# Reordering the attention, value-mix and result-store steps of a five-engine software pipeline, with a two-deep transposed-probability buffer

A Trainium2 kernel in raw Bass, reviewed for correctness before it was run.

## The reference

~~~python
import numpy as np
import jax
import jax.numpy as jnp
def _softmax(x, axis=-1):
    return jax.nn.softmax(x, axis=axis)
def _gelu(x):
    return jax.nn.gelu(x, approximate=True)
def _silu(x):
    return jax.nn.silu(x)
def _sigmoid(x):
    return jax.nn.sigmoid(x)
def _layernorm(x, axis=-1, eps=1e-05):
    m = jnp.mean(x, axis=axis, keepdims=True)
    v = jnp.var(x, axis=axis, keepdims=True)
    return (x - m) / jnp.sqrt(v + eps)
def _scatter_add(tgt, idx, src, axis=0):
    return tgt.at[idx].add(src)
def _segment_sum(src, seg, n):
    return jax.ops.segment_sum(src, seg, n)
kernel_name = 'mk_metaformer_d1_conv_nchw128_r2_b13d08'
def setup_inputs(seed: int=0):
    np.random.seed(seed)
    _w = jnp.asarray
    def _rec_inputs():
        import jax
        import jax.numpy as jnp
        _gk = jax.random.key(seed)
        x = -0.000125 + 0.9999 * jax.random.normal(jax.random.fold_in(_gk, 1), (4, 64, 128, 128), jnp.float32)
        return x
    x = _rec_inputs()
    def _L0_conv_setup():
        import jax, jax.numpy as jnp
        import numpy as np
        WS = 8
        HEADS = 4
        def _rel_pos_index(ws):
            coords = np.stack(np.meshgrid(np.arange(ws), np.arange(ws), indexing='ij'))
            flat = coords.reshape(2, -1)
            rel = flat[:, :, None] - flat[:, None, :]
            rel = rel.transpose(1, 2, 0).astype(np.int64)
            rel[:, :, 0] += ws - 1
            rel[:, :, 1] += ws - 1
            rel[:, :, 0] *= 2 * ws - 1
            return rel.sum(-1)
        _REL_IDX = jnp.asarray(_rel_pos_index(WS))
        key = jax.random.key(seed)
        ks = jax.random.split(key, 8)
        dim = 64
        return {'x': jax.random.normal(ks[0], (4, dim, 128, 128), jnp.float32), 'Wq': jax.random.normal(ks[1], (dim, dim), jnp.float32) * 0.02, 'bq': jax.random.normal(ks[2], (dim,), jnp.float32) * 0.02, 'Wkv': jax.random.normal(ks[3], (dim, 2 * dim), jnp.float32) * 0.02, 'bkv': jax.random.normal(ks[4], (2 * dim,), jnp.float32) * 0.02, 'rel_bias': jax.random.normal(ks[5], ((2 * WS - 1) ** 2, HEADS), jnp.float32) * 0.02, 'Wproj': jax.random.normal(ks[6], (dim, dim), jnp.float32) * 0.02, 'bproj': jax.random.normal(ks[7], (dim,), jnp.float32) * 0.02}
    _L0_conv_all = _L0_conv_setup()
    _L0_conv_in = {k: v for k, v in _L0_conv_all.items() if k in ('Wq', 'bq', 'Wkv', 'bkv', 'rel_bias', 'Wproj', 'bproj')}
    del _L0_conv_all
    def _L0_ffn_setup():
        import jax, jax.numpy as jnp
        import numpy as np
        B, N, D, C, E, K = (8, 4096, 64, 64, 8, 2)
        key = jax.random.key(seed)
        k0, k1, k2 = jax.random.split(key, 3)
        x = jax.random.normal(k0, (B, N, D), dtype=jnp.float32)
        router_w = jax.random.normal(k1, (D, E), dtype=jnp.float32) * 0.05
        router_b = jnp.zeros((E,), dtype=jnp.float32)
        expert_w = jax.random.normal(k2, (E, D, C), dtype=jnp.float32) * (1.0 / np.sqrt(D))
        expert_b = jnp.zeros((E, C), dtype=jnp.float32)
        return {'x': x, 'router_w': router_w, 'router_b': router_b, 'expert_w': expert_w, 'expert_b': expert_b}
    _L0_ffn_all = _L0_ffn_setup()
    _L0_ffn_in = {k: v for k, v in _L0_ffn_all.items() if k in ('router_w', 'router_b', 'expert_w', 'expert_b')}
    del _L0_ffn_all
    return {'x': x, 'L0_conv_Wq': _L0_conv_in['Wq'], 'L0_conv_bq': _L0_conv_in['bq'], 'L0_conv_Wkv': _L0_conv_in['Wkv'], 'L0_conv_bkv': _L0_conv_in['bkv'], 'L0_conv_rel_bias': _L0_conv_in['rel_bias'], 'L0_conv_Wproj': _L0_conv_in['Wproj'], 'L0_conv_bproj': _L0_conv_in['bproj'], 'L0_ffn_router_w': _L0_ffn_in['router_w'], 'L0_ffn_router_b': _L0_ffn_in['router_b'], 'L0_ffn_expert_w': _L0_ffn_in['expert_w'], 'L0_ffn_expert_b': _L0_ffn_in['expert_b']}
def reference(x, L0_conv_Wq, L0_conv_bq, L0_conv_Wkv, L0_conv_bkv, L0_conv_rel_bias, L0_conv_Wproj, L0_conv_bproj, L0_ffn_router_w, L0_ffn_router_b, L0_ffn_expert_w, L0_ffn_expert_b):
    import jax
    import jax.numpy as jnp
    def _L0_conv_ref(x, Wq, bq, Wkv, bkv, rel_bias, Wproj, bproj):
        import jax, jax.numpy as jnp
        import numpy as np
        WS = 8
        HEADS = 4
        def _rel_pos_index(ws):
            coords = np.stack(np.meshgrid(np.arange(ws), np.arange(ws), indexing='ij'))
            flat = coords.reshape(2, -1)
            rel = flat[:, :, None] - flat[:, None, :]
            rel = rel.transpose(1, 2, 0).astype(np.int64)
            rel[:, :, 0] += ws - 1
            rel[:, :, 1] += ws - 1
            rel[:, :, 0] *= 2 * ws - 1
            return rel.sum(-1)
        _REL_IDX = jnp.asarray(_rel_pos_index(WS))
        B, C, H, W = x.shape
        ws, nh = (WS, HEADS)
        N = ws * ws
        dh = C // nh
        xw = x.reshape(B, H // ws, ws, W // ws, ws, C)
        xw = xw.transpose(0, 1, 3, 2, 4, 5).reshape(-1, N, C)
        B_ = xw.shape[0]
        q = (xw @ Wq + bq).reshape(B_, N, nh, dh).transpose(0, 2, 1, 3)
        kv = (xw @ Wkv + bkv).reshape(B_, N, 2, nh, dh).transpose(2, 0, 3, 1, 4)
        k, v = (kv[0], kv[1])
        scale = dh ** (-0.5)
        attn = jnp.einsum('bhnd,bhmd->bhnm', q * scale, k)
        bias = rel_bias[_REL_IDX.reshape(-1)].reshape(N, N, nh).transpose(2, 0, 1)
        attn = jax.nn.softmax(attn + bias[None], axis=-1)
        out = jnp.einsum('bhnm,bhmd->bhnd', attn, v)
        out = out.transpose(0, 2, 1, 3).reshape(B_, N, C)
        out = out @ Wproj + bproj
        out = out.reshape(B, H // ws, W // ws, ws, ws, C)
        out = out.transpose(0, 1, 3, 2, 4, 5).reshape(B, H, W, C)
        return out.transpose(0, 3, 1, 2)
    def _L0_ffn_ref(x, router_w, router_b, expert_w, expert_b):
        import jax, jax.numpy as jnp
        import numpy as np
        B, N, D, C, E, K = (8, 4096, 64, 64, 8, 2)
        router_probs = jax.nn.softmax(x @ router_w + router_b, axis=-1)
        top_p, top_i = jax.lax.top_k(router_probs, K)
        top_p = top_p / jnp.sum(top_p, axis=-1, keepdims=True)
        expert_out = jnp.einsum('bnd,edc->bnec', x, expert_w) + expert_b
        gathered = jnp.take_along_axis(expert_out, top_i[..., None], axis=2)
        return jnp.einsum('bnk,bnkc->bnc', top_p, gathered)
    def _gn(v, G=32, eps=1e-05):
        B_, C_, H_, W_ = v.shape
        g = v.reshape(B_, G, C_ // G, H_, W_)
        m = jnp.mean(g, axis=(2, 3, 4), keepdims=True)
        s = jnp.var(g, axis=(2, 3, 4), keepdims=True)
        return ((g - m) / jnp.sqrt(s + eps)).reshape(v.shape)
    def _ln_c(v, eps=1e-06):
        m = jnp.mean(v, axis=1, keepdims=True)
        s = jnp.var(v, axis=1, keepdims=True)
        return (v - m) / jnp.sqrt(s + eps)
    def _ln_t(v, eps=1e-05):
        m = jnp.mean(v, axis=-1, keepdims=True)
        s = jnp.var(v, axis=-1, keepdims=True)
        return (v - m) / jnp.sqrt(s + eps)
    def _to_tokens(v):
        B_, C_, H_, W_ = v.shape
        return v.reshape(B_, C_, H_ * W_).transpose(0, 2, 1)
    def _from_tokens(t, like):
        B_, C_, H_, W_ = like.shape
        return t.transpose(0, 2, 1).reshape(B_, C_, H_, W_)
    x = x + _L0_conv_ref(_ln_c(x), L0_conv_Wq, L0_conv_bq, L0_conv_Wkv, L0_conv_bkv, L0_conv_rel_bias, L0_conv_Wproj, L0_conv_bproj)
    t = _to_tokens(x)
    t = t + _L0_ffn_ref(_ln_t(t), L0_ffn_router_w, L0_ffn_router_b, L0_ffn_expert_w, L0_ffn_expert_b)
    x = _from_tokens(t, x)
    return x
_drawn_inputs = setup_inputs
def setup_inputs(seed=0):
    import zlib
    import numpy as np
    out = dict(_drawn_inputs(seed))
    spreads = {'L0_ffn_router_b': (0.0, 0.1), 'L0_ffn_expert_b': (0.0, 0.1)}
    factors = {'L0_conv_Wq': 31.734, 'L0_conv_bq': 197.63, 'L0_conv_rel_bias': 46.251}
    for name, (base, spread) in spreads.items():
        noise = np.random.default_rng([zlib.crc32(name.encode()), seed]).standard_normal(out[name].shape)
        drawn = base * np.exp(spread * noise) if base else spread * noise
        out[name] = jnp.asarray(drawn.astype(out[name].dtype))
    for name, factor in factors.items():
        out[name] = (out[name] * factor).astype(out[name].dtype)
    return out
~~~

## The kernel before

This version passed the check below.

Parts that the change does not touch are left out, as marked.

~~~python
from collections import namedtuple
from contextlib import ExitStack
import numpy as np
import concourse.bass as bass
from concourse import mybir
F32 = mybir.dt.float32
BF16 = mybir.dt.bfloat16
ALU = mybir.AluOpType
ACT = mybir.ActivationFunctionType
AX = mybir.AxisListType
BATCH, C, H, W = 4, 64, 128, 128
P = 128
HEADS, DH = 4, 16
WS = 8
NTOK = WS * WS
STRIPS = C // 4
PAIRS = 8
UNITS = PAIRS // 2
BANK = 512
EXPERTS = 8
MIXES = EXPERTS
ON_POOL = (2, 6)
ON_DVE = tuple(u for u in range(MIXES) if u not in ON_POOL)
TG = 4
ROWS = 8
GROUPS = C // 4
RING = 4
SQUARES, PLANES, SCALES = range(3)
CHUNK = 32
PARTS = 3
GATE_PARTS = (0, 0, 0, 1, 1, 1, 2, 2)
BIAS_PARTS = (0, 1, 2, 0, 1, 2, 0, 1)
STAGES = ("project", "attend", "output", "route", "mix")
LN_C_EPS, LN_T_EPS = 1e-6, 1e-5
Work = namedtuple("Work", "batch take sums step", defaults=(None, None, None, None))
class Sem:
    def __init__(self, sem, per=1, primed=0):
# ... lines 38 to 40 left out
def build(nc, x, wqkv, qkvb, kmask, kbias, wproj, wrout, brout, wexp, bexp, bmask, relb, ident, sel, rank, bproj, out):
    ctx = ExitStack()
    with ctx:
        def sb(name, shape, dt=F32):
            return ctx.enter_context(nc.sbuf_tensor(name, shape, dt))
        def sem(name, per=1, primed=0):
            s = Sem(ctx.enter_context(nc.semaphore(name)), per, primed)
# ... lines 48 to 55 left out
        w_proj = sb("w_proj", [P, 2, C])
        b_proj = sb("b_proj", [P, C])
        w_rout = sb("w_rout", [P, ROUT])
        b_rout = sb("b_rout", [P, 1])
        w_exp = sb("w_exp", [P, MIXES // 2, C])
        b_exp = sb("b_exp", [P, P])
        b_exp_part = sb("b_exp_part", [P, PARTS, P], BF16)
        b_mask = sb("b_mask", [P, PARTS])
        b_exp_all = sb("b_exp_all", [P, P], BF16)
        rel = sb("rel", [P, HEADS * 2 * NTOK])
        idn = sb("idn", [P, P])
        idn16 = sb("idn16", [P, P], BF16)
        gate_sel = sb("gate_sel", [P, MIXES, P])
        gate_sel16 = sb("gate_sel16", [P, MIXES, P], BF16)
        e_rank = sb("e_rank", [P, ROWS, EXPERTS])
        mhalf = sb("mhalf", [P, H])
        x_in = sb("x_in", [P, RING, 4, W])
        xt = sb("xt", [P, 2 * C, H])
        x_sq = sb("x_sq", [P, 2, 4, H])
        plane_sum = sb("plane_sum", [P, 4, H])
        sums2 = sb("sums2", [P, H, GROUPS // 2])
        st = sb("st", [P, 5, H])
        rstd = sb("rstd", [P, 2, H])
        m_rstd = sb("m_rstd", [P, 2, H])
        xn = sb("xn", [P, 4, H])
        q_t = sb("q_t", [P, 2, PAIRS, NTOK])
        k_m = sb("k_m", [P, 2, PAIRS, 2, NTOK])
        v_t = sb("v_t", [P, UNITS, 2, NTOK])
        v_bd = sb("v_bd", [P, 2, UNITS, 2, HEADS, 2 * DH])
        ones_bd = sb("ones_bd", [P, 2 * DH])
        prob = sb("prob", [P, UNITS, HEADS, 2, NTOK])
        mx = sb("mx", [P, UNITS, 2 * HEADS])
        prob_t = sb("prob_t", [P, UNITS, HEADS, P])
        sum_b = sb("sum_b", [P, BANK])
        r_in = sb("r_in", [P, CHUNK])
        r_out = sb("r_out", [P, CHUNK])
        r_b = sb("r_b", [P, BANK])
        o_t = sb("o_t", [P, ROWS, W // 2])
        x_b = sb("x_b", [P, ROWS, C])
        x2 = sb("x2", [P, 2, ROWS, C])
        ln = sb("ln", [P, 4, ROWS])
        xc = sb("xc", [P, ROWS, C])
        xc2 = sb("xc2", [P, ROWS, C + 1])
        t_n = sb("t_n", [P, ROWS, C])
        t_rout = sb("t_rout", [P, BANK])
        l_t = sb("l_t", [P, P])
        t_t = sb("t_t", [P, 2, 2, BANK])
        first_hot = sb("first_hot", [P, ROWS, EXPERTS])
        rs = sb("rs", [P, 6, ROWS])
        g3 = sb("g3", [P, 4, len(GATE_PARTS), 2 * EXPERTS], BF16)
        g_t = sb("g_t", [P, BANK], BF16)
        t_g = sb("t_g", [P, TG, BANK])
        g_copy = sb("g_copy", [P, 2, BANK])
        y_out = sb("y_out", [P, 4, W])
        FIRST_SQ = (x_sq, prob[:, 0:2].rearrange("p i h n k -> p (i h n k)").rearrange("p (m c h) -> p m c h", m=2, c=4))
        B_S = ctx.enter_context(nc.psum_tensor("bank_s", [P, 2, BANK], F32))
        B_T, B_O, B_E, B_P, B_G, B_Y = (
            ctx.enter_context(nc.psum_tensor(f"bank_{n}", [P, BANK], F32)) for n in "toepgy")
        S_S = B_S[:, :, :].rearrange("p g (i e n k) -> p g i e n k", i=2, e=2, n=2)
        B_GATE = (B_G, B_P)
        idn_loaded = ctx.enter_context(nc.semaphore("idn_loaded"))
        loads = ctx.enter_context(nc.semaphore("weights_loaded"))
        x_loaded = [Sem(ctx.enter_context(nc.semaphore(f"x_loaded{r}"))) for r in range(RING)]
        passed = ctx.enter_context(nc.semaphore("passed"))
        stored = ctx.enter_context(nc.semaphore("stored"))
# ... lines 121 to 144 left out
        mx_ready = sem("mx_ready", 2)
        s_shifted = sem("s_shifted", UNITS)
        p_ready = sem("p_ready", UNITS)
        pt_done = sem("pt_done", UNITS)
        pt_ready = sem("pt_ready", UNITS)
# ... lines 150 to 182 left out
        recip_rows = nc.dram_tensor("recip_rows", [2 * HEADS, BANK], F32).ap()
# ... lines 184 to 186 left out
        ALL_LOADED = 16 * len(consts)
        block = ctx.enter_context(nc.Block())
        def planned(j):
# ... lines 190 to 196 left out
            return Work()
        def pipeline(eng, slot, take, sum_up, means):
            on = STAGES
            for t in range(GROUPS // RING):
# ... lines 201 to 216 left out
        def _(sp):
# ... lines 218 to 233 left out
            def spread_reciprocals(g):
                sp.wait_ge(recip_ready.sem, recip_ready.at(g, 1))
                sp.dma_start(recip_rows.rearrange("a (c x) -> (a c) x", x=CHUNK), r_out[:, :]).then_inc(recip_kept.sem, 16)
                sp.wait_ge(recip_kept.sem, recip_kept.at(g, 16))
                sp.dma_start(r_b[:, :], recip_rows.unsqueeze(1).broadcast_to([2 * HEADS, DH, BANK])
                             ).then_inc(recip_spread.sem, 16)
            def spread_tokens(g, p):
                sp.wait_ge(tt_ready.sem, tt_ready.at(g, 1))
                for a in range(2):
                    for copy in range(2):
                        sp.dma_start(t_t[C * copy:C * copy + C, p, a, :], t_rout[C * a:C * a + C, :]
                                     ).then_inc(t_spread.sem, 16)
            def store(g):
                sp.wait_ge(y_ready.sem, y_ready.at(g, 1))
                for a in range(2):
                    dst = out[bass.ds(g // STRIPS, 1), :, bass.ds((g % STRIPS) * ROWS + 4 * a, 4), :]
                    sp.dma_start(dst.rearrange("o c k w -> (o c) k w"), y_out[C * a:C * a + C]).then_inc(stored, 16)
            def slot(j, p, work, on):
                projecting, attending, outputting, routing_on, mixing = stages(on)
                if outputting:
                    cut_sums(j - 1)
                if outputting:
                    spread_reciprocals(j - 1)
                if routing_on:
                    if outputting:
                        sp.wait_ge(recip_spread.sem, recip_spread.at(j - 1, 16))
                    spread_tokens(j - 2, p)
                if work.take:
                    t, r = work.take
                    load(work.batch * GROUPS + t * RING + RING, 2 * r, 2)
                if mixing:
                    store(j - 3)
            for t in range(1, GROUPS // RING):
                load(t * RING, 0, RING)
            for dst, src in consts:
                sp.dma_start(dst[tuple(slice(None) for _ in dst.shape)], src).then_inc(loads, 16)
            load(GROUPS, 0, RING)
            pipeline(sp, slot, lambda batch, t, r: None, lambda batch: None, lambda batch: None)
            sp.wait_ge(stored, BATCH * STRIPS * 32 + 1)
        @block.tensor
        def _(pe):
            mm, tr = nc.tensor.matmul, nc.tensor.transpose
            pe.wait_ge(idn_loaded, 16)
            def take(batch, t, r, m, g=None):
                n = 2 * r + m
                dst = B_T if g is not None or m == 0 else B_S[:, 0, :]
                pe.wait_ge(x_loaded[n].sem, (batch * (GROUPS // RING) + t + 1) * 16)
                if g is None:
                    pe.wait_ge(xt_ready.sem, xt_ready.at(t * RING, max(n - 1, 0)))
                else:
                    pe.wait_ge(pt_ready.sem, pt_ready.at(g, 2 * m + 1))
                for c in range(4):
                    last = tr(dst[:, c * H:(c + 1) * H], x_in[:, n, c, :], idn[:, :])
                last.then_inc(x_turned.sem, 1)
            def project(g, parts):
                if parts == QUERIES:
                    pe.wait_ge(k_ready.sem, k_ready.at(g, 2))
                    pe.wait_ge(v_ready.sem, v_ready.at(g, 1))
                else:
                    pe.wait_ge(xn_ready.sem, xn_ready.at(g, 2))
                    if not (isinstance(g, int) and g == 0):
                        pe.wait_ge(s_biased.sem, s_biased.at(g))
                pe.sem_inc(passed, 1)
                for i in parts:
                    for n in range(2):
                        for ab in range(2):
                            for half in range(2):
                                rows = slice(C * half, C * half + C)
                                src = xn[rows, :, :].rearrange("p c (hh n ab i l) -> p n ab i (c hh) l", hh=2, n=2, ab=2, l=4)
                                dst = B_S[C * ab:C * ab + C, half, 256 * (i == 2):256 * (i == 2) + 256]
                                dst = dst.rearrange("p (i n a l) -> p n i a l" if i == 2 else "p (n i a l) -> p n i a l",
                                                    n=2, i=UNITS, l=4)
                                last = mm(dst[:, n], w_qkv[rows, i, :], src[:, n, ab], start=True, stop=True,
                                          skip_group_check=True)
                last.then_inc(qkv_done.sem, 1)
            def turn_values(g, attending):
                pe.wait_ge(v_ready.sem, v_ready.at(g, 1))
                if attending:
                    pe.wait_ge(pt_ready.sem, pt_ready.at(g - 1, 4))
                for i in range(UNITS):
                    last = tr(B_T[:, i * P:(i + 1) * P], v_t[:, i, :, :].rearrange("p n t -> p (n t)"), idn[:, :])
                last.then_inc(vrow_done.sem, 1)
            def scores(g, p, pair):
                if pair == 0:
                    pe.wait_ge(q_ready.sem, q_ready.at(g, 1))
                    pe.wait_ge(k_ready.sem, k_ready.at(g, 2))
                if not (isinstance(g, int) and g == 0 and pair == 0):
                    pe.wait_ge(s_biased.sem, s_biased.at(g, pair))
                for i in range(2):
                    for n in range(2):
                        for b in range(2):
                            for hp in range(2):
                                rows = slice(C * b + 2 * DH * hp, C * b + 2 * DH * hp + 2 * DH)
                                w = UNITS * n + 2 * pair + i
                                last = mm(S_S[C * b:C * b + C, hp, i, :, n, :], q_t[rows, p, w, :], k_m[rows, p, w, :, :],
                                          start=True, stop=True, skip_group_check=True)
                last.then_inc(s_done.sem, 1)
            def turn_probs(g, i, work):
                pe.wait_ge(p_ready.sem, p_ready.at(g, i + 1))
                if i == 0:
                    pe.wait_ge(vbd_ready.sem, vbd_ready.at(g, 2))
                elif i in (1, 3) and work.take:
                    t, r = work.take
                    pe.wait_ge(xt_ready.sem, xt_ready.at(work.batch * GROUPS + t * RING, 2 * r + i // 2 + 1))
                else:
                    pe.wait_ge(pt_ready.sem, pt_ready.at(g, i))
                for h in range(HEADS):
                    last = tr(B_T[:, h * P:(h + 1) * P], prob[:, i, h].rearrange("p n k -> p (n k)"), idn[:, :])
                last.then_inc(pt_done.sem, 1)
            def values(g, p):
                pe.wait_ge(pt_ready.sem, pt_ready.at(g, 4))
                pe.wait_ge(vbd_ready.sem, vbd_ready.at(g, 2))
                pe.wait_ge(x2_ready.sem, x2_ready.at(g))
                for i in range(UNITS):
                    for b in range(2):
                        at = (UNITS * b + i) * NTOK
                        for h in range(HEADS):
                            rows = slice(2 * DH * h, 2 * DH * h + 2 * DH)
                            last = mm(B_O[rows, at:at + NTOK], v_bd[:, p, i, b, h, :],
                                      prob_t[:, i, h, b * NTOK:(b + 1) * NTOK], start=True, stop=True,
                                      skip_group_check=True)
                last.then_inc(o_done.sem, 1)
            def prob_sums(g):
                if not (isinstance(g, int) and g == 0):
                    pe.wait_ge(sum_copied.sem, sum_copied.at(g))
                if not (isinstance(g, int) and g < 2):
                    pe.wait_ge(tg_dve.sem, tg_dve.at(g - 2))
                for i in range(UNITS):
                    for h in range(HEADS):
                        rows = slice(2 * DH * h, 2 * DH * h + 2 * DH)
                        dst = B_P[rows, :].rearrange("p (b i q) -> p b i q", b=2, i=UNITS)[:, :, i, :]
                        last = mm(dst, ones_bd[:, :], prob_t[:, i, h, :].rearrange("p (b q) -> p b q", b=2),
                                  start=True, stop=True, skip_group_check=True)
                last.then_inc(sum_done.sem, 1)
            def project_out(g):
                pe.wait_ge(ot_ready.sem, ot_ready.at(g, 1))
                for r in range(ROWS):
                    at = (2 * (r % 4) + r // 4) * C
                    for n in range(2):
                        last = mm(B_O[C * n:C * n + C, at:at + C], o_t[:, r, :], w_proj[:, n, :],
                                  start=True, stop=True, skip_group_check=True)
                last.then_inc(proj_done.sem, 1)
            def turn_tokens(g):
                pe.wait_ge(t_ready.sem, t_ready.at(g, 1))
                if not (isinstance(g, int) and g == 0):
                    pe.wait_ge(route.sem, route.at(g))
                for k in range(4):
                    src = t_n[:, 2 * k:2 * k + 2, :].rearrange("p a c -> p (a c)")
                    last = tr(B_E[:, k * P:(k + 1) * P], src, idn[:, :])
                last.then_inc(tt_done.sem, 1)
            def logits(g):
                pe.wait_ge(tt_ready.sem, tt_ready.at(g, 1))
                for k in range(4):
                    last = mm(B_E[ROUT * k:ROUT * k + ROUT, 0:P], w_rout[:, :], t_rout[:, k * P:(k + 1) * P],
                              start=True, stop=True, skip_group_check=True)
                last.then_inc(rout_done.sem, 1)
            def turn_logits(g):
                pe.wait_ge(rout_ready.sem, rout_ready.at(g, 1))
                tr(B_E[:, 0:P], l_t[:, :], idn[:, :]).then_inc(logits_done.sem, 1)
            def turn_gates(g):
# ... lines 394 to 396 left out
                for k in range(4):
                    last = tr(gt16[:, k * P:(k + 1) * P], g3[:, k].rearrange("p a e -> p (a e)"), idn16[:, :])
                last.then_inc(gt_done.sem, 1)
            def residual(g, p):
                pe.wait_ge(y_ready.sem, y_ready.at(g))
                for k in range(4):
                    src = x2[:, p, 2 * k:2 * k + 2, :].rearrange("p a c -> p (a c)")
                    mm(B_Y[:, k * P:(k + 1) * P], src, idn[:, :], is_transpose=True, start=(k == 0), stop=False,
                       skip_group_check=True)
            def expert_biases(g):
                pe.wait_ge(gt_ready.sem, gt_ready.at(g, 1))
                mm(B_Y[:, :], b_exp_all[:, :], g_t[:, :], start=False, stop=False, skip_group_check=True)
            def gates(g, u):
                if u == 1:
                    pe.wait_ge(sum_copied.sem, sum_copied.at(min(g + 2, LAST) if isinstance(g, int) else g + 2, 1))
                elif u and u - 2 in ON_POOL:
                    pe.wait_ge(g_copied.sem, g_copied.at(g, ON_POOL.index(u - 2) + 1))
                elif u:
                    pe.wait_ge(tg_dve.sem, tg_dve.at(g, ON_DVE.index(u - 2) + 1))
                mm(B_GATE[u % 2][:, :], gate_sel16[:, u, :], g_t[:, :], start=True, stop=True
                   ).then_inc(gate_done[u % 2].sem, 1)
            def experts(g, pair):
# ... lines 419 to 422 left out
                    else:
                        pe.wait_ge(tg_dve.sem, tg_dve.at(g, ON_DVE.index(u) + 1))
                for a in range(2):
                    mm(B_Y[C * a:C * a + C, :], w_exp[:, pair, :], t_g[:, (2 * pair + a) % TG, :], start=False,
                       stop=(pair == MIXES // 2 - 1), skip_group_check=True).then_inc(y_done.sem, 1)
            def slot(j, p, work, on):
                projecting, attending, outputting, routing_on, mixing = stages(on)
                if isinstance(j, int) and j == 0:
                    pe.wait_ge(set_dve.sem, SET_DVE)
                if attending:
                    scores(j, p, 1)
                if outputting:
                    values(j - 1, 1 - p)
                    prob_sums(j - 1)
                if projecting:
                    project(j + 1, KEYS_VALUES)
                if attending:
                    turn_probs(j, 0, work)
                if mixing:
                    residual(j - 3, 1 - p)
                    turn_gates(j - 3)
                if work.take:
                    take(work.batch, *work.take, 0, j)
                elif attending:
                    turn_probs(j, 1, work)
                if routing_on:
                    turn_tokens(j - 2)
                if mixing:
                    expert_biases(j - 3)
                    gates(j - 3, 0)
                    gates(j - 3, 1)
                if routing_on:
                    logits(j - 2)
                if attending and work.take:
                    turn_probs(j, 1, work)
                if mixing:
                    gates(j - 3, 2)
                if routing_on:
                    turn_logits(j - 2)
                if mixing:
                    gates(j - 3, 3)
                if projecting:
                    project(j + 1, QUERIES)
                if mixing:
                    experts(j - 3, 0)
                if attending:
                    turn_probs(j, 2, work)
                if mixing:
                    gates(j - 3, 4)
                if projecting:
                    scores(j + 1, 1 - p, 0)
                if work.take:
                    take(work.batch, *work.take, 1, j)
                if mixing:
                    experts(j - 3, 1)
                if mixing:
                    gates(j - 3, 6)
                if attending:
                    turn_probs(j, 3, work)
                if mixing:
                    gates(j - 3, 5)
                if outputting:
                    project_out(j - 1)
                if mixing:
                    gates(j - 3, 7)
                if projecting:
                    turn_values(j + 1, attending)
                if mixing:
                    experts(j - 3, 2)
                    experts(j - 3, 3)
            def weights(batch):
                pe.wait_ge(loads, ALL_LOADED)
                pe.wait_ge(set_pool.sem, SET_POOL)
            def first_take(batch, t, r):
                for m in range(2):
                    take(batch, t, r, m)
            pipeline(pe, slot, first_take, weights, lambda batch: None)
        @block.scalar
        def _(act):
            A = nc.scalar.activation
            def take(batch, t, r, m, src):
                n = batch * GROUPS + t * RING
                plane = (n % (2 * GROUPS)) * 4
                dst = xt[:, bass.ds(plane + (2 * r + m) * 4, 4), :]
                act.wait_ge(x_turned.sem, x_turned.at(n, 2 * r + m + 1))
                act.sem_inc(passed, 1)
                A(dst, src.rearrange("p (c h) -> p c h", c=4), ACT.Copy).then_inc(xt_ready.sem, 1)
            def square_planes(batch, t, r, m, dst=x_sq):
                n = batch * GROUPS + t * RING
                plane = (n % (2 * GROUPS)) * 4
                act.wait_ge(xt_ready.sem, xt_ready.at(n, 2 * r + m + 1))
                act.wait_ge(sq_sums.sem, sq_sums.at(batch, max(t * 2 + r - (batch == 0), 0)))
                act.sem_inc(passed, 1)
                A(dst[:, m], xt[:, bass.ds(plane + (2 * r + m) * 4, 4), :], ACT.Square).then_inc(sq_ready.sem, 1)
            def first_take(batch, t, r):
                for m in range(2):
                    take(batch, t, r, m, (B_T[:, :], B_S[:, 0, :])[m])
                for m in range(2):
                    square_planes(batch, t, r, m, FIRST_SQ[r])
# ... lines 522 to 524 left out
            def first_root(batch):
# ... lines 526 to 528 left out
                act.wait_ge(loads, ALL_LOADED)
                A(q_bias[:, :], b_qkv[:, 0:1], ACT.Copy, scale=float(DH) ** -0.5).then_inc(set_act.sem, 1)
                act.wait_ge(set_act.sem, 2)
            def copy_q(g, p):
                act.wait_ge(qkv_done.sem, qkv_done.at(g, 2))
                A(q_t[:, p].rearrange("p v (s g) -> p g v s", g=2), B_S[:, :, 0:256].rearrange("p g (v s) -> p g v s", v=PAIRS),
                  ACT.Identity, bias=q_bias[:, :], scale=float(DH) ** -0.5).then_inc(q_ready.sem, 1)
            def copy_k(g, p, e):
                act.wait_ge(qkv_done.sem, qkv_done.at(g, 1))
                A(k_m[:, p, :, e, :].rearrange("p v (g s) -> p g v s", g=2),
                  B_S[:, :, 0:256].rearrange("p g (v s) -> p g v s", v=PAIRS), ACT.Identity,
                  bias=k_bias[:, e:e + 1], scale=k_mask[:, e:e + 1]).then_inc(k_ready.sem, 1)
            def copy_v(g):
                act.wait_ge(qkv_done.sem, qkv_done.at(g, 1))
                A(v_t[:, :, :, :].rearrange("p i n (g s) -> p g (i n) s", g=2),
                  B_S[:, :, 256:512].rearrange("p g (v s) -> p g v s", v=PAIRS), ACT.Identity,
                  bias=b_qkv[:, 2:3]).then_inc(v_ready.sem, 1)
            def spread_values(g, p):
                act.wait_ge(vrow_done.sem, vrow_done.at(g, 1))
                for n in range(2):
                    rows, cols = slice(C * n, C * n + C), slice(DH * n, DH * n + DH)
                    A(v_bd[rows, p].rearrange("p i b h c -> p (i b h) c")[:, :, cols],
                      B_T[rows, :].rearrange("p (s c) -> p s c", c=DH), ACT.Copy).then_inc(vbd_ready.sem, 1)
            def exps(g, i):
                act.wait_ge(s_shifted.sem, s_shifted.at(g, i + 1))
                A(prob[:, i], prob[:, i], ACT.Exp).then_inc(p_ready.sem, 1)
            def copy_probs(g, i):
                act.wait_ge(pt_done.sem, pt_done.at(g, i + 1))
                A(prob_t[:, i].rearrange("p h q -> p (h q)"), B_T[:, :], ACT.Copy).then_inc(pt_ready.sem, 1)
            def copy_sums(g):
                act.wait_ge(sum_done.sem, sum_done.at(g, 1))
                A(sum_b[:, :], B_P[:, :], ACT.Copy).then_inc(sum_copied.sem, 1)
            def square(g):
                act.wait_ge(xc_ready.sem, xc_ready.at(g, 1))
                A(xc2[:, :, 0:C], xc[:, :, :], ACT.Square).then_inc(xc2_ready.sem, 1)
            def copy_tokens(g):
                act.wait_ge(tt_done.sem, tt_done.at(g, 1))
                act.wait_ge(t_spread.sem, t_spread.at(g))
                A(t_rout[:, :], B_E[:, :], ACT.Copy, scale=float(C) ** 0.5).then_inc(tt_ready.sem, 1)
            def copy_logits(g):
                act.wait_ge(rout_done.sem, rout_done.at(g, 1))
                A(l_t[:, :], B_E[:, 0:P], ACT.Identity, bias=b_rout[:, :]).then_inc(rout_ready.sem, 1)
            def gate_exp(g):
                act.wait_ge(route.sem, route.at(g, ROUTE_GAP))
                A(rs[:, 3, :], rs[:, 2, :], ACT.Exp).then_inc(e_ready.sem, 1)
                act.wait_ge(e_ready.sem, e_ready.at(g, 1))
                A(rs[:, 4, :], rs[:, 3, :], ACT.Copy, bias=1.0).then_inc(e_ready.sem, 1)
            def copy_turned_gates(g):
                act.wait_ge(gt_done.sem, gt_done.at(g, 1))
                A(g_t[:, :], B_G[:, :].bitcast(BF16)[:, 0:BANK], ACT.Copy).then_inc(gt_ready.sem, 1)
            def copy_gates(g, u):
                act.wait_ge(gate_done[u % 2].sem, gate_done[u % 2].at(g, u // 2 + 1))
                A(g_copy[:, ON_POOL.index(u) % 2, :], B_G[:, :], ACT.Copy).then_inc(g_copied.sem, 1)
            def copy_result(g):
                act.wait_ge(y_done.sem, y_done.at(g, MIXES))
                act.wait_ge(stored, g * 32 + 1)
                A(y_out[:, :, :].rearrange("p k w -> p (k w)"), B_Y[:, :], ACT.Copy).then_inc(y_ready.sem, 1)
            def slot(j, p, work, on):
                projecting, attending, outputting, routing_on, mixing = stages(on)
                if outputting:
                    copy_sums(j - 1)
                if projecting:
                    copy_k(j + 1, 1 - p, 0)
                if attending:
                    copy_probs(j, 0)
                if mixing:
                    copy_turned_gates(j - 3)
                if projecting:
                    copy_k(j + 1, 1 - p, 1)
                if work.take:
                    take(work.batch, *work.take, 0, B_T[:, :])
                if routing_on:
                    copy_tokens(j - 2)
                    copy_logits(j - 2)
                if projecting:
                    copy_v(j + 1)
                if attending:
                    copy_probs(j, 1)
                if attending:
                    exps(j, 2)
                if mixing:
                    copy_gates(j - 3, 2)
                if projecting:
                    copy_q(j + 1, 1 - p)
                if attending:
                    exps(j, 3)
                    copy_probs(j, 2)
                if routing_on:
                    gate_exp(j - 2)
                if work.take:
                    square_planes(work.batch, *work.take, 0)
                    take(work.batch, *work.take, 1, B_T[:, :])
                if mixing:
                    copy_gates(j - 3, 6)
                if attending:
                    copy_probs(j, 3)
                if work.take:
                    square_planes(work.batch, *work.take, 1)
                if work.step == PLANES:
                    root(work.batch)
                if projecting:
                    exps(j + 1, 0)
                    spread_values(j + 1, 1 - p)
                if outputting:
                    square(j - 1)
                if projecting:
                    exps(j + 1, 1)
                if mixing:
                    copy_result(j - 3)
            pipeline(act, slot, first_take, first_root, lambda batch: None)
        @block.vector
        def _(dve):
            V = nc.vector
            V.memset(v_bd[:, :, :, :, :, :], 0.0).then_inc(set_dve.sem, 1)
            V.memset(ones_bd[:, :], 0.0).then_inc(set_dve.sem, 1)
            dve.wait_ge(set_dve.sem, 2)
            for n in range(2):
                V.memset(ones_bd[C * n:C * n + C, DH * n:DH * n + DH], 1.0).then_inc(set_dve.sem, 1)
            def prepare_weights():
                dve.wait_ge(loads, ALL_LOADED)
                dve.wait_ge(idn_loaded, 16)
                V.tensor_copy(idn16[:, :], idn[:, :]).then_inc(set_dve.sem, 1)
                V.tensor_copy(gate_sel16[:, :, :], gate_sel[:, :, :]).then_inc(set_dve.sem, 1)
                V.tensor_copy(b_exp_part[:, 0, :], b_exp[:, :]).then_inc(set_dve.sem, 1)
                for part in range(1, PARTS):
# ... lines 654 to 719 left out
            def bias(g, pair):
                dve.wait_ge(s_done.sem, s_done.at(g, pair + 1))
                V.tensor_tensor(prob[:, 2 * pair:2 * pair + 2].rearrange("p i (g e) n k -> p g i (e n k)", e=2),
                                B_S[:, :, :].rearrange("p g (i s) -> p g i s", i=2),
                                rel[:, :].rearrange("p (g s) -> p g s", g=2).unsqueeze(2).broadcast_to(
                                    [P, 2, 2, HEADS * NTOK]), ALU.add).then_inc(s_biased.sem, 1)
            def maxima(g, pair):
                dve.wait_ge(s_biased.sem, s_biased.at(g, pair + 1))
                V.tensor_reduce(mx[:, 2 * pair:2 * pair + 2, :].rearrange("p i s -> p (i s)"),
                                prob[:, 2 * pair:2 * pair + 2].rearrange("p i h n k -> p (i h n) k"), AX.X,
                                ALU.max).then_inc(mx_ready.sem, 1)
            def reciprocals(g):
                dve.wait_ge(sum_cut.sem, sum_cut.at(g, 16))
                V.reciprocal(r_out[:, :], r_in[:, :]).then_inc(recip_ready.sem, 1)
            def normalise(g):
                dve.wait_ge(o_done.sem, o_done.at(g, 1))
                dve.wait_ge(recip_spread.sem, recip_spread.at(g, 16))
# ... lines 737 to 755 left out
            def routing(g, first_step, last_step):
# ... lines 757 to 766 left out
                for step in range(first_step, last_step + 1):
# ... lines 768 to 804 left out
                    elif step == 15:
                        V.tensor_tensor(gates, hot, over_experts(share), ALU.mult).then_inc(route.sem, 1)
                    elif step == 16:
                        V.tensor_copy(g3[:, :, 0:3, :], thrice(by_pair[0], 3)).then_inc(route.sem, 1)
# ... lines 809 to 814 left out
            def gate(g, p, u):
# ... lines 816 to 818 left out
                dve.wait_ge(y_done.sem, y_done.at(g, max(u - TG + 1, 0)))
                V.tensor_tensor(t_g[:, u % TG, :], t_t[:, p, u % 2, :], B_GATE[u % 2][:, :], ALU.mult).then_inc(tg_dve.sem, 1)
            def slot(j, p, work, on):
                projecting, attending, outputting, routing_on, mixing = stages(on)
                if mixing:
                    routing(j - 3, 9, 14)
                if attending:
                    bias(j, 1)
                if routing_on:
                    token_variance(j - 2)
                if mixing:
                    routing(j - 3, 15, 19)
                if attending:
                    maxima(j, 1)
                if work.step == SQUARES:
                    total_squares(work.batch)
                if outputting:
                    reciprocals(j - 1)
                if work.step == PLANES:
                    total_planes(work.batch)
                if work.step == SCALES:
                    turn_root(work.batch)
                if mixing:
                    gate(j - 3, 1 - p, 0)
                    gate(j - 3, 1 - p, 1)
                if work.sums:
                    sum_squares(work.batch, *work.sums)
                if routing_on:
                    routing(j - 2, 1, 8)
                if mixing:
                    gate(j - 3, 1 - p, 3)
                    gate(j - 3, 1 - p, 4)
                if projecting:
                    bias(j + 1, 0)
                if outputting:
                    normalise(j - 1)
                if mixing:
                    gate(j - 3, 1 - p, 5)
                if projecting:
                    maxima(j + 1, 0)
                if outputting:
                    add_input(j - 1, 1 - p)
                if mixing:
                    gate(j - 3, 1 - p, 7)
                if outputting:
                    token_mean(j - 1, 1 - p)
            pipeline(dve, slot, first_sums, first_statistics, lambda batch: None)
        @block.gpsimd
        def _(pool):
            G = nc.gpsimd
            G.memset(mhalf[:, :], -0.5).then_inc(set_pool.sem, 1)
            pool.wait_ge(set_pool.sem, 1)
# ... lines 871 to 983 left out
SET_DVE = 15
SET_POOL = 1
LAST = BATCH * STRIPS - 1
ROUTE_GAP = 7
ROUT = 32
KEYS_VALUES, QUERIES = (1, 2), (0,)
ROUTE_AT = 64
LN_AT = 448
# ... lines 992 to 995 left out
_SHAPE = (BATCH, C, H, W)
def kernel(x, L0_conv_Wq, L0_conv_bq, L0_conv_Wkv, L0_conv_bkv, L0_conv_rel_bias, L0_conv_Wproj, L0_conv_bproj,
# ... lines 998 to 1050 left out
    args = [nc.dram_tensor(f"in_{k}", v.shape, F32, kind="ExternalInput").ap() for k, v in arrays.items()]
    out = nc.dram_tensor("out_y", _SHAPE, F32, kind="ExternalOutput").ap()
# ... lines 1053 to 1056 left out
~~~

## The change

The change shortens the critical path at the start of each slot. The tensor engine now does the probability sums and the next probability transpose before the K/V projection and the value product. `prob_t` gains a parity dimension so that group j's transposes can land while group j-1's are still being read. The result copy and store of a group move into the following slot, with one extra copy and store after the pipeline. `gate_sel` is staged inside `t_g`, which is idle until mixing starts, to pay for part of the larger buffer.

~~~diff
--- before.py
+++ after.py
@@ -64,9 +64,8 @@
         b_exp_all = sb("b_exp_all", [P, P], BF16)
         rel = sb("rel", [P, HEADS * 2 * NTOK])
         idn = sb("idn", [P, P])
         idn16 = sb("idn16", [P, P], BF16)
-        gate_sel = sb("gate_sel", [P, MIXES, P])
         gate_sel16 = sb("gate_sel16", [P, MIXES, P], BF16)
         e_rank = sb("e_rank", [P, ROWS, EXPERTS])
         mhalf = sb("mhalf", [P, H])
         x_in = sb("x_in", [P, RING, 4, W])
@@ -84,9 +83,9 @@
         v_bd = sb("v_bd", [P, 2, UNITS, 2, HEADS, 2 * DH])
         ones_bd = sb("ones_bd", [P, 2 * DH])
         prob = sb("prob", [P, UNITS, HEADS, 2, NTOK])
         mx = sb("mx", [P, UNITS, 2 * HEADS])
-        prob_t = sb("prob_t", [P, UNITS, HEADS, P])
+        prob_t = sb("prob_t", [P, 2, UNITS, HEADS, P])
         sum_b = sb("sum_b", [P, BANK])
         r_in = sb("r_in", [P, CHUNK])
         r_out = sb("r_out", [P, CHUNK])
         r_b = sb("r_b", [P, BANK])
@@ -104,8 +103,9 @@
         rs = sb("rs", [P, 6, ROWS])
         g3 = sb("g3", [P, 4, len(GATE_PARTS), 2 * EXPERTS], BF16)
         g_t = sb("g_t", [P, BANK], BF16)
         t_g = sb("t_g", [P, TG, BANK])
+        gate_sel = t_g[:, 0:2, :].rearrange("p n (m q) -> p (n m) q", q=P)
         g_copy = sb("g_copy", [P, 2, BANK])
         y_out = sb("y_out", [P, 4, W])
         FIRST_SQ = (x_sq, prob[:, 0:2].rearrange("p i h n k -> p (i h n k)").rearrange("p (m c h) -> p m c h", m=2, c=4))
         B_S = ctx.enter_context(nc.psum_tensor("bank_s", [P, 2, BANK], F32))
@@ -251,8 +251,10 @@
             def slot(j, p, work, on):
                 projecting, attending, outputting, routing_on, mixing = stages(on)
                 if outputting:
                     cut_sums(j - 1)
+                if j > 3:
+                    store(j - 4)
                 if outputting:
                     spread_reciprocals(j - 1)
                 if routing_on:
                     if outputting:
@@ -260,16 +262,15 @@
                     spread_tokens(j - 2, p)
                 if work.take:
                     t, r = work.take
                     load(work.batch * GROUPS + t * RING + RING, 2 * r, 2)
-                if mixing:
-                    store(j - 3)
             for t in range(1, GROUPS // RING):
                 load(t * RING, 0, RING)
             for dst, src in consts:
                 sp.dma_start(dst[tuple(slice(None) for _ in dst.shape)], src).then_inc(loads, 16)
             load(GROUPS, 0, RING)
             pipeline(sp, slot, lambda batch, t, r: None, lambda batch: None, lambda batch: None)
+            store(LAST)
             sp.wait_ge(stored, BATCH * STRIPS * 32 + 1)
         @block.tensor
         def _(pe):
             mm, tr = nc.tensor.matmul, nc.tensor.transpose
@@ -349,21 +350,21 @@
                         at = (UNITS * b + i) * NTOK
                         for h in range(HEADS):
                             rows = slice(2 * DH * h, 2 * DH * h + 2 * DH)
                             last = mm(B_O[rows, at:at + NTOK], v_bd[:, p, i, b, h, :],
-                                      prob_t[:, i, h, b * NTOK:(b + 1) * NTOK], start=True, stop=True,
+                                      prob_t[:, p, i, h, b * NTOK:(b + 1) * NTOK], start=True, stop=True,
                                       skip_group_check=True)
                 last.then_inc(o_done.sem, 1)
-            def prob_sums(g):
+            def prob_sums(g, p):
                 if not (isinstance(g, int) and g == 0):
                     pe.wait_ge(sum_copied.sem, sum_copied.at(g))
                 if not (isinstance(g, int) and g < 2):
                     pe.wait_ge(tg_dve.sem, tg_dve.at(g - 2))
                 for i in range(UNITS):
                     for h in range(HEADS):
                         rows = slice(2 * DH * h, 2 * DH * h + 2 * DH)
                         dst = B_P[rows, :].rearrange("p (b i q) -> p b i q", b=2, i=UNITS)[:, :, i, :]
-                        last = mm(dst, ones_bd[:, :], prob_t[:, i, h, :].rearrange("p (b q) -> p b q", b=2),
+                        last = mm(dst, ones_bd[:, :], prob_t[:, p, i, h, :].rearrange("p (b q) -> p b q", b=2),
                                   start=True, stop=True, skip_group_check=True)
                 last.then_inc(sum_done.sem, 1)
             def project_out(g):
                 pe.wait_ge(ot_ready.sem, ot_ready.at(g, 1))
@@ -431,14 +432,15 @@
                     pe.wait_ge(set_dve.sem, SET_DVE)
                 if attending:
                     scores(j, p, 1)
                 if outputting:
-                    values(j - 1, 1 - p)
-                    prob_sums(j - 1)
+                    prob_sums(j - 1, 1 - p)
+                if attending:
+                    turn_probs(j, 0, work)
                 if projecting:
                     project(j + 1, KEYS_VALUES)
-                if attending:
-                    turn_probs(j, 0, work)
+                if outputting:
+                    values(j - 1, 1 - p)
                 if mixing:
                     residual(j - 3, 1 - p)
                     turn_gates(j - 3)
                 if work.take:
@@ -482,13 +484,12 @@
                 if mixing:
                     gates(j - 3, 5)
                 if outputting:
                     project_out(j - 1)
-                if mixing:
-                    gates(j - 3, 7)
                 if projecting:
                     turn_values(j + 1, attending)
                 if mixing:
+                    gates(j - 3, 7)
                     experts(j - 3, 2)
                     experts(j - 3, 3)
             def weights(batch):
                 pe.wait_ge(loads, ALL_LOADED)
@@ -551,11 +552,11 @@
                       B_T[rows, :].rearrange("p (s c) -> p s c", c=DH), ACT.Copy).then_inc(vbd_ready.sem, 1)
             def exps(g, i):
                 act.wait_ge(s_shifted.sem, s_shifted.at(g, i + 1))
                 A(prob[:, i], prob[:, i], ACT.Exp).then_inc(p_ready.sem, 1)
-            def copy_probs(g, i):
+            def copy_probs(g, p, i):
                 act.wait_ge(pt_done.sem, pt_done.at(g, i + 1))
-                A(prob_t[:, i].rearrange("p h q -> p (h q)"), B_T[:, :], ACT.Copy).then_inc(pt_ready.sem, 1)
+                A(prob_t[:, p, i].rearrange("p h q -> p (h q)"), B_T[:, :], ACT.Copy).then_inc(pt_ready.sem, 1)
             def copy_sums(g):
                 act.wait_ge(sum_done.sem, sum_done.at(g, 1))
                 A(sum_b[:, :], B_P[:, :], ACT.Copy).then_inc(sum_copied.sem, 1)
             def square(g):
@@ -586,43 +587,49 @@
             def slot(j, p, work, on):
                 projecting, attending, outputting, routing_on, mixing = stages(on)
                 if outputting:
                     copy_sums(j - 1)
+                if attending:
+                    copy_probs(j, p, 0)
+                if j > 3:
+                    copy_result(j - 4)
                 if projecting:
                     copy_k(j + 1, 1 - p, 0)
-                if attending:
-                    copy_probs(j, 0)
+                    copy_k(j + 1, 1 - p, 1)
+                    if not work.take:
+                        copy_v(j + 1)
                 if mixing:
                     copy_turned_gates(j - 3)
-                if projecting:
-                    copy_k(j + 1, 1 - p, 1)
                 if work.take:
                     take(work.batch, *work.take, 0, B_T[:, :])
                 if routing_on:
                     copy_tokens(j - 2)
+                if projecting and work.take:
+                    copy_v(j + 1)
+                if attending and not work.take:
+                    copy_probs(j, p, 1)
+                if routing_on:
                     copy_logits(j - 2)
-                if projecting:
-                    copy_v(j + 1)
-                if attending:
-                    copy_probs(j, 1)
+                if attending and work.take:
+                    copy_probs(j, p, 1)
                 if attending:
                     exps(j, 2)
                 if mixing:
                     copy_gates(j - 3, 2)
                 if projecting:
                     copy_q(j + 1, 1 - p)
                 if attending:
                     exps(j, 3)
-                    copy_probs(j, 2)
+                    copy_probs(j, p, 2)
                 if routing_on:
                     gate_exp(j - 2)
                 if work.take:
                     square_planes(work.batch, *work.take, 0)
                     take(work.batch, *work.take, 1, B_T[:, :])
                 if mixing:
                     copy_gates(j - 3, 6)
                 if attending:
-                    copy_probs(j, 3)
+                    copy_probs(j, p, 3)
                 if work.take:
                     square_planes(work.batch, *work.take, 1)
                 if work.step == PLANES:
                     root(work.batch)
@@ -632,11 +639,10 @@
                 if outputting:
                     square(j - 1)
                 if projecting:
                     exps(j + 1, 1)
-                if mixing:
-                    copy_result(j - 3)
             pipeline(act, slot, first_take, first_root, lambda batch: None)
+            copy_result(LAST)
         @block.vector
         def _(dve):
             V = nc.vector
             V.memset(v_bd[:, :, :, :, :, :], 0.0).then_inc(set_dve.sem, 1)
@@ -847,16 +853,15 @@
                     routing(j - 2, 1, 8)
                 if mixing:
                     gate(j - 3, 1 - p, 3)
                     gate(j - 3, 1 - p, 4)
+                if outputting:
+                    normalise(j - 1)
                 if projecting:
                     bias(j + 1, 0)
-                if outputting:
-                    normalise(j - 1)
+                    maxima(j + 1, 0)
                 if mixing:
                     gate(j - 3, 1 - p, 5)
-                if projecting:
-                    maxima(j + 1, 0)
                 if outputting:
                     add_input(j - 1, 1 - p)
                 if mixing:
                     gate(j - 3, 1 - p, 7)
~~~

## The check

The check is the build for the chip, then a run in the instruction-level simulator with its race detector on. The run must end, and the outputs must be finite and agree with the reference within bounds. The ways it can end:

A. it passes
B. a data race: two accesses to the same memory (SBUF, PSUM or DRAM) that nothing orders, a PSUM bank conflict among them
C. a semaphore race: a wait that different increments can meet, or an increment or clear that is not ordered with a wait and can change what the wait sees
D. deadlock or hang: instructions wait on each other for ever, whether the build finds the cycle, the simulator stops, or the run times out
E. NaN or inf turns up in an output or on the way
F. wrong values: finite, but they differ from the reference by more than the check allows
G. a read of memory that was never written or still holds another tile's data, or an access out of bounds
H. the build refuses the kernel: no space, an operand or instruction that the hardware rules do not allow, or a check of the builder such as low-precision accumulation
I. the chip stops the program with an error

## The review, before the run

**Space and aliasing.** `prob_t` grows from 8 to 16 KiB per partition and `gate_sel` gives back 4 KiB. The listed tensors total about 190 KiB, below the roughly 208 KiB that the Trainium skill's page "SBUF — State Buffer" calls usable. `t_g[:, 0:2, :]` holds 1024 floats, exactly 8×128. VectorE casts it to `gate_sel16` after `loads`. Only VectorE later writes ring slots 0 and 1, because Pool's u = 2 and 6 use slot 2. Safe.

**`prob_t` reuse.** `copy_probs(j, p, i)` waits on `pt_done` of group j. The readers of that half, `prob_sums(j-2, p)` and `values(j-2, p)`, come earlier on PE, in slot j-1. The parities match. Safe.

**`v_bd`.** `spread_values(j+1, 1-p)` waits on `vrow_done`, and `turn_values` still follows `values(j-1, 1-p)` on PE. Safe.

**`sum_b`, `r_in`, `r_b`.** `prob_sums` no longer follows the `x2_ready` wait in `values`. `project_out(j-2)` in slot j-1 still waits on `ot_ready`, which follows `recip_spread` and `sum_cut`. Safe.

**PSUM.**
- B_P: `tg_dve.at(g - 2)` covers the last odd gate, and `gates(…, 1)` waits on `sum_copied`.
- B_T: `turn_probs(j, 0)` waits on `vbd_ready`.
- B_O: `values` waits on `x2_ready`.
- B_Y: `residual(j-3)` waits on `y_ready.at(j-3)`, given by `copy_result(j-4)` early in the same ACT slot.

**Deadlock.** In both take and non-take slots, each ACT wait on a PE step names one that precedes the PE step needing ACT's answer. SP's `store(j-4)` needs only `copy_result(j-4)`, which needs PE's slot j-1 and `store(j-5)`. No cycle found.

**Counts.** `j > 3` runs groups 0 to 62 over slots 4 to 66, and `LAST` = 63 follows the pipeline. `copy_v` and `copy_probs(…, 1)` run once on either branch.

**`if j > 3` on a loop value.** Other places guard with `isinstance(g, int)`. If j is symbolic in the steady loop, this relies on the comparison being truthy. That is a small build risk.

**`prob_sums` and `pt_ready`: least trusted.** Before, `values(j-1)` ran first, and its `pe.wait_ge(pt_ready.sem, pt_ready.at(g, 4))` also protected the sums. Now `prob_sums` runs first and waits only on `sum_copied.at(g)` and `tg_dve.at(g - 2)`. In slots 1 to 63 the order still holds. `turn_values(j, attending)` at the end of slot j-1 waits on `pt_ready.at(j-1, 4)`.

The drain breaks this. Slot 63 attends to group 63 but has no group 64 to project, so `if projecting: turn_values(j + 1, attending)` is skipped. Slot 64 then opens on PE with `prob_sums(63, …)`, which reads `prob_t[:, 1, 0..3]`.

PE's last probability wait is in `turn_probs(63, 3)`: `pt_ready.at(63, 3)`, covering copies 0 to 2. The later PE waits do not cover copy 3:
- `gates(60, 5)`, `gates(60, 7)` and `experts(60, 2/3)` follow `tg_dve`, and very likely a Pool counterpart in the hidden lines.
- Pool's u = 6 product follows ACT's `copy_gates(60, 6)`, which ACT issues before `copy_probs(63, p, 3)`.
- `project_out(62)` follows `normalise(62)`.
- `sum_copied.at(63)` is met by `copy_sums(62)` at the top of ACT's slot 63.
- `tg_dve.at(61)` ends at `gate(60, 7)`. In the visible code nothing before that on VectorE needs copy 3.

So ACT's write of `prob_t[:, 1, 3]` and PE's matmul read of it have no semaphore between them. The Trainium skill's architecture page says engines order themselves only through semaphores. The copy will usually have finished by then, so the values would probably be right, but an ordering-based detector reports the pair. The wait inside `values(63)` now comes too late.

**Numerics.** Arithmetic and dtypes are unchanged.

Chances: A 15%, B 69%, C 2%, D 4%, E 1%, F 2%, G 1%, H 5%, I 1%.

Forecast: B.

## The result

The version failed with a data race.

~~~text
RaceCondition: Single-core race (core 0)
READ(prob_t) without proper synchronization with prior op WRITE(prob_t) which is Activation instruction #1646, but this READ is only synchronized with Activation instructions through #1645.
Prior Instruction I-19367 : ACT Activation wait:S[pt_done]>=256 out=[dt.float32@prob_t_set+3584:[[4096, 128], [1, 512]]] in=[dt.float32@bank_t_set:[[512, 128], [1, 512]], 0, 1, 0] func=ActivationFunctionType.Copy  update:S[pt_ready]++1
Current Instruction I-15609 :  PE Matmult out=[dt.float32@bank_p_set+192:[[512, 32], [256, 2], [1, 64]]] in=[dt.float32@prob_t_set+3584:[[4096, 128], [1, 128]], dt.float32@ones_bd_set:[[32, 128], [1, 32]]] start_tensor_calc=True stop_tensor_calc=True tile_size=(128, 32) tile_position=(0, 0) 
~~~

## The repair

A later version passed the same check. Against the failing version:

~~~diff
--- before.py
+++ after.py
@@ -349,18 +349,19 @@
                     for b in range(2):
                         at = (UNITS * b + i) * NTOK
                         for h in range(HEADS):
                             rows = slice(2 * DH * h, 2 * DH * h + 2 * DH)
                             last = mm(B_O[rows, at:at + NTOK], v_bd[:, p, i, b, h, :],
                                       prob_t[:, p, i, h, b * NTOK:(b + 1) * NTOK], start=True, stop=True,
                                       skip_group_check=True)
                 last.then_inc(o_done.sem, 1)
             def prob_sums(g, p):
+                pe.wait_ge(pt_ready.sem, pt_ready.at(g, 4))
                 if not (isinstance(g, int) and g == 0):
                     pe.wait_ge(sum_copied.sem, sum_copied.at(g))
                 if not (isinstance(g, int) and g < 2):
                     pe.wait_ge(tg_dve.sem, tg_dve.at(g - 2))
                 for i in range(UNITS):
                     for h in range(HEADS):
                         rows = slice(2 * DH * h, 2 * DH * h + 2 * DH)
                         dst = B_P[rows, :].rearrange("p (b i q) -> p b i q", b=2, i=UNITS)[:, :, i, :]
                         last = mm(dst, ones_bd[:, :], prob_t[:, p, i, h, :].rearrange("p (b q) -> p b q", b=2),
~~~

## Why

**The fault.** The change moved `prob_sums(j - 1, 1 - p)` to the front of the tensor engine's slot, right after `scores(j, p, 1)`, and put `values(j - 1, 1 - p)` after `project(j + 1, KEYS_VALUES)`. Both functions read `prob_t`, but only `values` opens with `pe.wait_ge(pt_ready.sem, pt_ready.at(g, 4))`. In the version before, `values` ran first, so its wait also covered the sums. `prob_sums` itself waited only on `sum_copied` and `tg_dve`, which guard its output bank `B_P`, not its input.

**Which access it is.** The message can be decoded from the printed shapes.
- `prob_t` holds 2 × 4 × 4 × 128 = 4096 floats per partition, with stride 2048 for parity and 512 for `i`. Offset 3584 = 2048 + 3 × 512, so the write is parity 1, `i` = 3.
- The write waits for `S[pt_done]>=256`. With four increments a group, 256 = 4 × 63 + 4, which is `copy_probs(63, p, 3)`. The body of `Sem` is left out, but the number fits it counting from zero.
- The read writes `bank_p_set+192`, and 192 = 3 × 64 is `i` = 3 in `B_P`. It covers 32 output rows at tile position (0, 0), so `h` = 0. This is the first `i` = 3 matmul of `prob_sums(63, …)`.

**Why only the last group.** For earlier groups, PE's previous slot has, near its end, `turn_values(j + 1, attending)`, which waits on `pt_ready.at(g - 1, 4)`. That wait covers all four copies before the next slot's `prob_sums`. In slot 63 there is no group 64 to project, so `turn_values` is skipped.

PE's order from there is `turn_probs(63, 3)`, then the remaining mixing steps of group 60 and `project_out(62)`, then `prob_sums(63, …)` at the head of slot 64. With no input taken in that slot, `turn_probs(63, 3)` waits for `pt_ready.at(63, 3)`, that is copies 0 to 2. None of the visible waits after it needs copy 3.

The tool says the read is ordered behind Activation instructions "only … through #1645", while the write is #1646: PE is exactly one instruction short. In ACT's printed order, without a take, the activation before `copy_probs(63, p, 3)` is `copy_gates(60, 6)`. PE can inherit its order through the Pool product and `experts(60, 3)`, though Pool's lines and part of `experts` are left out.

**The repair.** One line is added at the head of `prob_sums`: `pe.wait_ge(pt_ready.sem, pt_ready.at(g, 4))`. For group 63 PE now waits for the increment that the reported write carries, `update:S[pt_ready]++1`. This is a cure, not a silencing. The wait stands on the engine that reads, before the first read, and on the semaphore of the very write that was unordered.

For earlier groups the line repeats what `turn_values` already waited for. The repair touches nothing else, so the two-deep `prob_t`, the `gate_sel` alias, the late result copy and store, and the VectorE and ScalarE reordering are not the cause.

**Not settled.** The bodies of `stages`, `planned` and `pipeline` are left out. That slot 63 neither projects nor takes is read from the group counts and the message. The identity of #1645 is inferred. No run shows whether the values came out wrong.

## On a chip

It can do harm: the Trainium skill's architecture page says the engines run in parallel, are ordered only by semaphores, and that unsynchronised access to the same memory is a real hazard. If PE got ahead, it could sum what that half of `prob_t` held before, by the code group 61's `i` = 3 block, and give wrong softmax denominators in group 63. No run shown tells how often the timing would allow that.

## The review in hindsight

The review was right, in letter and in place. The deciding step was to ask which wait in the old order had protected `prob_sums`, and then whether its substitute, `turn_values(j, attending)`, exists in every slot. It found that the substitute sits under `if projecting` and vanishes in slot 63. It then went through the later PE waits that the printed code shows, up to `prob_sums(63, …)`, to show that none reaches copy 3. It named `prob_t[:, 1, 3]`, which is the tool's offset 3584.

One small gap: it placed PE's last probability wait of slot 63 in `turn_probs(63, 3)` without saying that this holds only when `work.take` is empty there. With a take, `turn_probs` waits on `xt_ready` instead, and the same `pt_ready.at(63, 3)` stands in `take`. The forecast does not depend on it. Its remark that the copy will usually have finished rests on no run.

## What to carry to other kernels

When two consumers of one buffer are swapped, check whether the one that now runs first had been relying on the other's wait. If another step's wait stands in for it, follow that step through the first and last trips of the pipeline, where conditional stages drop out. Where the stand-in is conditional, give the reader its own wait on the producer's semaphore, as the repair that passed here did.
